# A change to a kernel

A Trainium2 kernel in raw Bass. Each change is traced through the code before it is run; then its result is given, and at the end why.

## The inputs

The reference program's inputs, by name, type and shape:

~~~text
x: float32 [16, 128, 256]
ctx_2048: float32 [16, 128, 256]
mask_BxSx4224_bf0: bool [16, 128, 528]
L0_xattn_wq: float32 [256, 256]
L0_xattn_wk: float32 [256, 256]
L0_xattn_wv: float32 [256, 256]
L0_xattn_wo: float32 [256, 256]
L0_ffn_wa: float32 [256, 16]
L0_ffn_rg: float32 [16, 256, 128]
L0_ffn_rgb: float32 [16, 128]
L0_ffn_rw1: float32 [16, 256, 128]
L0_ffn_rb1: float32 [16, 128]
L0_ffn_rw2: float32 [16, 128, 256]
L0_ffn_rb2: float32 [16, 256]
L0_ffn_sg: float32 [2, 256, 128]
L0_ffn_sgb: float32 [2, 128]
L0_ffn_sw1: float32 [2, 256, 128]
L0_ffn_sb1: float32 [2, 128]
L0_ffn_sw2: float32 [2, 128, 256]
L0_ffn_sb2: float32 [2, 256]
L1_xattn_Wq: float32 [128, 128]
L1_xattn_bq: float32 [128]
L1_xattn_Wk: float32 [32, 128]
L1_xattn_bk: float32 [32]
L1_xattn_Wv: float32 [32, 128]
L1_xattn_bv: float32 [32]
L1_xattn_Wo: float32 [128, 128]
L1_xattn_bo: float32 [128]
L1_ffn_W_up: float32 [1024, 256]
L1_ffn_W_gate: float32 [1024, 256]
L1_ffn_W_down: float32 [256, 1024]
~~~

## The kernel

This version passes the check below. Parts that the changes do not touch are left out, as marked.

~~~python
from contextlib import ExitStack
import numpy as np
import concourse.bass as bass
from concourse import mybir
ALU = mybir.AluOpType
ACT = mybir.ActivationFunctionType
AX = mybir.AxisListType
F32 = mybir.dt.float32
BF16 = mybir.dt.bfloat16
F16 = mybir.dt.float16
U32 = mybir.dt.uint32
I32 = mybir.dt.int32
P = 128
B = 16
D = 256
DB = D // P
GB = 4
NG = B // GB
TOK = GB * P
E = 16
ES = 18
F = 128
DE = 1024
EB = DE // P
H = 16
KV = 4
HD = P // H
T = D
TERMS = 3
ROWS = 48
X_SCALE = 1024.0
SPLIT_TOP = 8192.0
TINY = 1e-12
LN_EPS = 1e-5
QUANT_EPS = 1e-8
THIRDS = 3
ET = ES // THIRDS
CHUNKS = 3 * THIRDS
EW = 6 * D
BLOCKS = 2 * B + E
PAIRS = BLOCKS // 2
SLOTS = BLOCKS * P
SHARED_FIRST = B
UNITS = [("shared", n // 2, n % 2) for n in range(SHARED_FIRST)]
UNITS += [("routed", n, 0) for n in range(PAIRS)]
LAST_ROUTED = SHARED_FIRST + PAIRS - 1
LOADS = [u for u in UNITS if u[0] == "routed" or u[2] == 0]
XT_SLOTS = 6
WS_SLOTS = 4
YO_SLOTS = 3
def load_of(i):
    kind, n, _ = UNITS[i]
    return LOADS.index((kind, n, 0))
SHARED_UNIT = {(n, e): i for i, (kind, n, e) in enumerate(UNITS) if kind == "shared"}
LAST_USER = {load_of(i): i for i in range(len(UNITS))}
ABS_AT = {3: 0, 24: 1, 36: 2}
QUANT_AT = {7: 0, 26: 1, 39: 2}
PAIRS_C = GB // 2
SPG = PAIRS_C * KV
DVE_SPLITS = (0, 1, 3)
# ... lines 61 to 67 stand in the diff
        room = 0 if pauses(s) else STEPS if s > STEPS else min(2, max(0, s - 2 - t))
        at.append(list(range(t, min(t + room, STEPS))))
        t += len(at[-1])
    return at
def front():
    p = [("rows0", 0), ("xt", 0), ("q", 0), ("rows0", 1), ("mags", 0), ("k", 0), ("mags", 1), ("mags", 2), ("s", 0), ("mags", 3)]
    mags = {(0, "v"): (4,), (0, "pt"): (5, 6), (0, "q"): (7, 8)}
    high = {(0, "kv1"): (0,), (1, "pt"): (1,), (1, "k"): (2,), (1, "gates"): (3,), (2, "pt"): (4,), (2, "k"): (5,), (2, "gates"): (6,),
            (3, "pt"): (7,), (3, "route"): (8,)}
    for g in range(NG):
        later = [("xt", g + 1)] if g + 1 < NG else []
        later += [("v", g), ("pt", g)]
        later += [("q", g + 1)] if g + 1 < NG else []
        later += [("rank", g - 2)] if g >= 2 else []
        later += [("xt2", g - 1)] if g else []
        later += [("at", g)]
        later += [("k", g + 1)] if g + 1 < NG else []
        later += [("scales",)] if g == 0 else []
        later += [("route", g - 1)] if g else []
        later += [("o", g)]
        later += [("rows0", g + 2)] if g + 2 < NG else []
        later += [("s", g + 1)] if g + 1 < NG else []
        later += [("rows1", g), ("kv1", g)]
        later += [("gates", g - 1)] if g else []
        for piece in later:
            p += [piece] + [("mags", n) for n in mags.get((g, piece[0]), ())] + [("high", n) for n in high.get((g, piece[0]), ())]
    return p
def experts():
    among = {0: [("route", 3), ("gates", 3)], 2: [("rank", 3), ("turned",), ("total",)], 3: [("starts",)],
             4: [("blocks",)]}
    for g in range(NG):
        among[7 + g] = [("bias2", g)]
    for i, n in ABS_AT.items():
        among.setdefault(i, []).append(("abs", n))
    for i, n in QUANT_AT.items():
        among.setdefault(i, []).append(("quant", n))
    among[0] += [("keys", 0)]
    among[3] += [("allsum", 0)]
    among[8] += [("raw", 1)]
    among[25] = [("allsum", 1)]
    among[27] = [("raw", 2)]
    among[37] = [("allsum", 2)]
    p = [("hidden", 0), ("split", 0), ("hidden", 1), ("split", 1), ("rank", 2), ("xt2", 3)]
    for i in range(len(UNITS)):
        p += [("down", i)]
        if i + 2 < len(UNITS):
            p += [("hidden", i + 2)]
        p += [("evict", i)]
        if i + 2 < len(UNITS):
            p += [("split", i + 2)]
        p += among.get(i, [])
    p += [("gather", 0), ("combine", 0), ("combine", 1), ("rows2", 0), ("gather", 1), ("q1", 0), ("q1", 1), ("q1r", 0), ("q1r", 1),
          ("combine", 2), ("combine", 3), ("rows2", 1), ("q1", 2), ("q1", 3), ("q1r", 2), ("q1r", 3), ("gather", 2), ("gather", 3)]
    return p
def around(s):
    g, o = divmod(s, SPG)
    side = [[], [], [], []]
    if g + 1 < NG:
        t = GB * (g + 1)
        if o == 1:
            for n in range(GB):
                side[n] += [("combine", t + n)]
            side[2] += [("rows2", t // 2)]
        if o == 2:
            side[0] += [("rows2", t // 2 + 1)]
        if o == 3:
            side[0] += [("keys", g + 1)]
            side[1] += [("q1", t)]
            side[2] += [("q1r", t)]
            side[3] += [("q1", t + 1)]
        if o == 4:
            side[0] += [("q1r", t + 1)]
            side[1] += [("q1", t + 2)]
            side[2] += [("q1r", t + 2)]
            side[3] += [("q1", t + 3)]
        if o == 5:
            side[0] += [("q1r", t + 3)]
            side[3] += [("gather", 2 * g + 4), ("gather", 2 * g + 5)] if g + 2 < NG else []
    if g:
        n = 2 * (g - 1)
        if o == 0:
            side[3] += [("inv", n)]
        if o == 1:
            side[3] += [("nd", n)]
        if o == 2 and g < NG:
            side[1] += [("o1", n)]
            side[2] += [("o1s", n)]
        if o == 4:
            side[1] += [("inv", n + 1)]
        if o == 5:
            side[1] += [("nd", n + 1)]
        if o == 6:
            side[1] += [("o1", n + 1)]
            side[2] += [("o1s", n + 1)]
            side[3] += [("rows4", g - 1)]
    if pauses(s):
        if o:
            e = EB * (g - 1)
# ... lines 166 to 172 stand in the diff
            side[1] += [("prod", e + 4), ("ffn", e + 6), ("prod", e + 5)]
            side[2] += [("ffn", e + 7), ("prod", e + 6), ("prod", e + 7)]
            side[3] += [("down4", 2 * g - 4), ("down4", 2 * g - 3), ("down4s", g - 2)]
    return side
def attention():
    p, flushed, last = [], set(), -1
    for s, steps in enumerate(scores()):
        going, side = s < STEPS, around(s)
        tiles = [(t, k) for t in steps for k in range(4)]
        each = len(tiles) // 4
        for n in range(4):
            if n == 1 and s % 2 == 0 and 0 < s <= STEPS:
                p += [("mt", s // 2 - 1)]
            if going:
                p += [("max", KV * s + n)]
            for t, k in tiles[each * n:each * n + each]:
                behind = t > 0 and t - 1 not in flushed
                if behind and k % 2 == 0:
                    p += [("pv", 2 * (t - 1) + k // 2)]
                p += [("st", 4 * t + k)]
                if behind and k == 2:
                    p += [("take", t - 1)]
                last = t
            if pauses(s) and n < 2 and last not in flushed:
                p += [("pv", 2 * last + n)]
                if n:
                    p += [("take", last)]
                    flushed.add(last)
            p += side[n]
# ... lines 202 to 210 stand in the diff
    for n in range(e + EB + 1, e + 2 * EB):
        p += [("ffn", n), ("prod", n - 1)]
    p += [("prod", e + 2 * EB - 1), ("down4", 2 * g), ("down4", 2 * g + 1), ("down4s", g)]
    return p
PIECES = front() + experts() + attention()
BANKS = 8
RINGS = {"main": (0, 1, 2, 3, 4, 5, 6), "max": (0, 1, 2), "st": (3, 4, 5, 6), "pv": (7,)}
def tiles_of(piece):
    what, *n = piece
    n = n[0] if n else 0
    two = [2 * n, 2 * n + 1]
    if what in ("xt", "q", "k", "v", "pt", "at", "xt2"):
        return [(what, m, "main", 1, 1) for m in two]
    if what in ("s", "o"):
        return [(what, m, "main", 1, 2) for m in two]
    if what in ("route", "rank", "turned", "total"):
        return [(what, n, "main", 1, 1)]
    if what == "starts":
        return [(what, n, "main", 1, 2)]
    if what == "blocks":
        return [(what, n, "main", 1, 2)]
    if what == "kv1":
        return [("k1", n, "main", 1, 2), ("v1", n, "main", 1, 1)]
    if what == "hidden":
        parts = 2 if UNITS[n][0] == "routed" else 1
        return [("gate", n, "main", 1, parts), ("up", n, "main", 1, parts)]
    if what == "down":
        return [("down" if UNITS[n][0] == "shared" else "downr", n, "main", 1, 1)]
    if what == "bias2":
        return [("ct", n, "main", 1, 1)] + [("bias2", m, "main", 1, 1) for m in two]
    if what == "q1":
        return [("q1", n, "max", 1, 2)]
    if what == "mt":
        return [("mt", n, "max", 1, 2)]
    if what == "max":
        return [("smax", m, "max", 1, 1) for m in two]
    if what == "st":
        return [("st", n, "st", 2, 1)]
    if what == "pv":
        return [("pv", n // 2, "pv", 1, 1)] if n % 2 == 0 else []
    if what == "o1":
        return [("o1", n, "max", 1, 1)]
    if what == "xt4":
        return [("xt4", m, "st", 1, 1) for m in two]
    if what == "ffn":
        return [("up4", n, "st", 1, 1), ("gate4", n, "st", 1, 1)]
    if what == "down4":
        return [("down4", n, "st", 1, 2)]
    return []
class Ring:
    def __init__(self):
        self.bank, self.full, self.empty, self.parts, self.after, self.counter = {}, {}, {}, {}, {}, {}
        owner, at, filled, emptied = {}, dict.fromkeys(RINGS, 0), {}, {}
        for piece in PIECES:
            for stage, n, ring, size, parts in tiles_of(piece):
                banks = [RINGS[ring][(at[ring] + b) % len(RINGS[ring])] for b in range(size)]
                at[ring] += size
                counter = self.counter[stage] = "tiles" if ring == "main" else stage
                filled[counter] = filled.get(counter, 0) + 1
                emptied[stage] = emptied.get(stage, 0) + parts
                self.bank[stage, n], self.parts[stage, n] = banks[0], parts
                self.full[stage, n], self.empty[stage, n] = filled[counter], emptied[stage]
                self.after[stage, n] = sorted({owner[b] for b in banks if b in owner})
# ... lines 274 to 280 left out
def rope_tables():
    inv = (np.float32(1.0) / np.float32(10000.0) ** (np.arange(0, HD, 2, dtype=np.float32) / np.float32(HD)))
    freq = np.arange(T, dtype=np.float32)[:, None] * inv.astype(np.float32)[None, :]
# ... lines 284 to 288 left out
    return np.ascontiguousarray(np.stack(q + k, axis=1))
def build(nc, a):
    with ExitStack() as ctx:
# ... lines 292 to 336 left out
        cum = sb("cum", [P, NG + 1, E], BF16)
# ... lines 338 to 348 left out
        mhi, mlo = sb("mhi", [32, 4, P], BF16), sb("mlo", [32, 4, P], BF16)
# ... lines 350 to 354 left out
        RW = sb("RW", [P, ES * EW // 2])
# ... lines 356 to 382 left out
        inv = sb("inv", [P, PAIRS_C, 64])
        num, den = (part(RS, 2048 + 1024 * k, 1024).rearrange("p (b k) -> p b k", b=GB) for k in range(2))
        U = [part(r, at, 2048).rearrange("p (h i k) -> p h i k", i=2, h=KV) for r, at in ((RS, 4096), (wqkvo, 0))]
        hlo = part(RS, 6144, 2048, F16).rearrange("p (e k) -> p e k", e=EB)
# ... lines 387 to 392 left out
        QS = [part(r, at, 4096, BF16).rearrange("p (b h k) -> p b h k", b=PAIRS_C, h=H) for r, at in ((xrow, 0), (RW, 4096))]
# ... lines 394 to 396 left out
        hhi = part(RW, 10240, 2048, F16).rearrange("p (e k) -> p e k", e=EB)
# ... lines 398 to 402 left out
        kd = nc.dram_tensor("k_scratch", [NG, TERMS, GB, HD, KV, T], BF16, kind="Internal").ap()
# ... lines 404 to 406 left out
        emptied = {st: sem(f"emptied_{st}") for st in RING.stages}
        x_in, ctx_in, ctxT_in = sems("x_in", NG), sems("ctx_in", 2), sems("ctxT_in", 2)
# ... lines 409 to 420 left out
        k_stored, xd_stored = sems("k_stored", NG), sems("xd_stored", NG)
# ... lines 422 to 432 left out
        m_stacked = sems("m_stacked", 4)
# ... lines 434 to 444 left out
        def empty(stage, n, done=None):
            return emptied[stage], RING.empty[stage, n] - (0 if done is None else RING.parts[stage, n] - done)
        def norm(n, g, count=1):
            return (n // 2 * NG + g) * count
# ... lines 449 to 451 left out
        def split_queries(eng, n):
            g, j = divmod(n, GB)
# ... lines 454 to 469 left out
        def _(sp):
# ... lines 471 to 479 left out
            def load_chunk(c):
                third, m = divmod(c, 3)
# ... lines 482 to 526 left out
            def at(g):
                if g + 2 < NG:
# ... lines 529 to 542 left out
            def kv1(g):
                if g == NG - 1:
# ... lines 545 to 547 left out
                if g + 2 < NG:
# ... lines 549 to 560 left out
            def evict(i):
# ... lines 562 to 566 left out
            def keys(g):
                sp.wait_ge(k_stored[g], 16)
                if g >= 2:
                    sp.wait_ge(*full("st", 4 * (SPG * (g - 1) - 1) + 3))
# ... lines 571 to 574 left out
                for i in range(2):
                    for r, term in enumerate((0, 0, 0, 1, 1, 2)):
                        sp.dma_start(KS[g % 2][64 * i + 8 * r:64 * i + 8 * r + 8, :, :, :].rearrange("d b h k -> d b (h k)"),
                                     kd[g, term].rearrange("(b i) d h k -> i d b (h k)", i=2)[i]).then_inc(k_stacked, 16)
            def q1(n):
                g, j = divmod(n, GB)
                i, p = j % 2, j // 2
                sp.wait_ge(q_split[i], n // 2 + 1)
                if g >= 2:
                    sp.wait_ge(*full("st", 4 * (SPG * (g - 1) - 1) + 3))
                if g:
                    sp.wait_ge(*full("smax", 64 * (g - 1) + 32 * p))
                if n == 0:
                    for k in range(NG):
                        sp.wait_ge(xd_stored[k], 16)
                if g == 0:
                    for r, term in enumerate((0, 1, 2, 0, 1, 0)):
                        at = 64 * i + HD * r
                        sp.dma_start(QS[0][at:at + HD, p, :, :].rearrange("r h k -> r (h k)"), qsplit[:, j, term, :])\
# ... lines 594 to 599 left out
            def stacked_queries(n):
                g, j = divmod(n, GB)
# ... lines 602 to 604 left out
                for r0, count in ((0, 3), (3, 2), (5, 1)):
                    at = 64 * i + HD * r0
                    sp.dma_start(QS[g % 2][at:at + HD * count, p, :, :].rearrange("r h k -> r (h k)"), flat[0:HD * count])\
                        .then_inc(q_stacked[j], 16)
            def take(t):
                if t % KV != KV - 1:
                    return
                g, p = divmod(t // KV, PAIRS_C)
                sp.wait_ge(*empty("pv", t))
                for q in range(KV):
                    sp.dma_start(inv[32 * q:32 * q + 32, p, :], U[p][32 * q + HD:32 * q + HD + 1, :, :, :].rearrange("r h i k -> r (h i k)"))\
                        .then_inc(sums_in[p], 16)
                if g:
                    sp.wait_ge(*full("o1", 2 * (g - 1) + p))
# ... lines 619 to 621 left out
            def inverses(n):
                g, p = divmod(n, PAIRS_C)
                sp.wait_ge(den_inv, n + 1)
                sp.dma_start(ud[n].rearrange("q h i (c k) -> (q h i c) k", k=64), inv[:, p, :]).then_inc(inv_stored, 16)
# ... lines 626 to 634 left out
            does = dict(at=at, kv1=kv1, down=down, evict=evict, keys=keys, q1r=q1, take=take, inv=inverses, down4s=down4)
# ... lines 636 to 638 left out
            sp.wait_ge(stored, 16 * NG)
        @block.gpsimd
        def _(pool):
# ... lines 642 to 687 left out
                pool.tensor_copy(terms[:, 1, :], kres).then_inc(k_step, 1)
                pool.wait_ge(k_step, 3 * g + 3)
                pool.tensor_tensor(terms[:, 2, :], kres, terms[:, 1, :], ALU.subtract).then_inc(k_split, 1)
            def scales():
                pool.wait_ge(mags_done, 12)
                pool.partition_all_reduce(mags_all[:], mags6[:], P, bass.bass_isa.ReduceOp.max).then_inc(mags_full, 1)
            def high(n):
                c = CHUNK_ORDER[n]
                third, m = divmod(c, 3)
                for h in range(2):
                    experts = slice(third * ET + 3 * h, third * ET + 3 * h + 3)
                    pool.wait_ge(w_high, 2 * n + h + 1)
                    pool.tensor_tensor(W_parts[:, experts, m, 1, :], scaled[:, h, :, :], W_parts[:, experts, m, 0, :], ALU.subtract)\
                        .then_inc(w_low, 1)
            def keys(g):
                if g:
                    return
                pool.wait_ge(w_low, 2 * CHUNKS)
                pool.memset(KS[0], 1.0).then_inc(pads, 1)
                pool.wait_ge(k_split, NG)
                pool.memset(KS[1], 1.0).then_inc(pads, 1)
                load_raw(0)
            def load_raw(n):
                if n:
                    pool.wait_ge(tern_done, n)
                else:
                    pool.wait_ge(*full("o", B // 2 - 1))
                pool.dma_start(raw, a[("wup", "wgate", "wdown")[n]]).then_inc(raw_in, 16)
            def blocks():
                pool.wait_ge(placed, 1)
                pool.wait_ge(row_lo, NG)
                pool.wait_ge(xs_zeroed, 16)
                for n in range(2 * B):
                    pool.indirect_dma_start(xs, bass.IndirectOffsetOnAxis(pos[:, n:n + 1], 0), rows[:, n // 2, :], None)\
                        .then_inc(scattered, 16)
            def quant(n):
                pool.wait_ge(abs_sums, n + 1)
                pool.partition_all_reduce(wsum[:, n, 1:2], wsum[:, n, 0:1], P, bass.bass_isa.ReduceOp.add).then_inc(abs_total, 1)
            def gather(n):
                if n >= 2:
                    pool.wait_ge(combined, 2 * (2 * n - 2))
                else:
                    for k in range(YO_SLOTS):
                        pool.wait_ge(y_stored[k], 16 * ((PAIRS - 1 - k) // YO_SLOTS + 1))
                for t in (2 * n, 2 * n + 1):
                    for k in range(2):
                        pool.indirect_dma_start(yk[:, t % GB, k, :], None, ys, bass.IndirectOffsetOnAxis(pos[:, 2 * t + k:2 * t + k + 1], 0))\
                            .then_inc(y_back[n % 2], 16)
            def rows2(n):
                pair = slice(2 * n, 2 * n + 2)
                pool.wait_ge(ln_mv[0], NG + n + 1)
                pool.tensor_scalar(var[0][:, pair], mv[0][:, pair, 1], LN_EPS, None, ALU.add).then_inc(ln_var[0], 1)
                pool.wait_ge(ln_var[0], NG + n + 1)
                pool.tensor_tensor(rstd[0][:, pair], var[0][:, pair], minus_half[:, 0:2], ALU.pow).then_inc(ln_rstd[0], 1)
                if n >= 2:
                    pool.wait_ge(ln_rstd[0], NG + n + 1)
                    normalise_pair(pool, n)
            def nd(n):
                g, p = divmod(n, 2)
                pool.wait_ge(nd_in[p], 32 * KV * (g + 1))
                for j in (2 * p, 2 * p + 1):
                    pool.tensor_tensor(num[:, j, :], num[:, j, :], den[:, j, :], ALU.mult).then_inc(normed, 1)
            def q1(n):
# ... lines 751 to 756 stand in the diff
                e = n % EB
                pool.wait_ge(h_hi, n + 1)
                if e == 0 and n:
# ... lines 760 to 766 stand in the diff
                if (what, *n) == ("rows0", 0):
                    masks()
        @block.scalar
        def _(act):
            def xt(g):
                for d in range(DB):
                    act.wait_ge(*full("xt", 2 * g + d))
                    act.activation(xnT[g % 2][:, d, :], tile("xt", 2 * g + d), ACT.Copy).then_inc(emptied["xt"], 1)
            def q(g):
                for e in range(DB):
                    act.wait_ge(*full("q", 2 * g + e))
                    act.activation(qT[g % 2][:, e, :], tile("q", 2 * g + e), ACT.Copy, scale=1.0 / 16.0).then_inc(emptied["q"], 1)
            def s(g):
                for j in range(GB):
                    n = GB * g + j
                    act.wait_ge(neg_max, n // 2 + 1)
                    act.activation(pr[g % 2][:, j, :], tile("s", n // 2)[:, (j % 2) * D:(j % 2 + 1) * D], ACT.Exp,
                                   bias=nmax[:, n:n + 1], accum_out=rsum[:, n:n + 1]).then_inc(emptied["s"], 1)
            def at(g):
                for n in range(2):
                    act.wait_ge(*full("at", 2 * g + n))
                    if g >= 2 and n == 0:
                        act.wait_ge(row_lo, g - 1)
                        act.wait_ge(base_sum, g - 1)
                    act.activation(atT[g % 2][:, 2 * n:2 * n + 2, :, :].rearrange("p a b c -> p (a b c)"), tile("at", 2 * g + n),
                                   ACT.Copy).then_inc(emptied["at"], 1)
            def rows1(g):
                act.wait_ge(ln_done[1], GB * (g + 1))
                act.activation(rows[:, GB * g:GB * g + GB, 0:D], xn1[g % 2], ACT.Copy, scale=X_SCALE).then_inc(row_hi, 1)
            def xt2(g):
                for d in range(DB):
                    act.wait_ge(*full("xt2", 2 * g + d))
                    act.activation(xnT2[:, d, :], tile("xt2", 2 * g + d), ACT.Copy).then_inc(emptied["xt2"], 1)
            def route(g):
                act.wait_ge(*full("route", g))
                if g:
                    act.wait_ge(gate_step, GATE_STEPS * (g - 1) + 1)
                act.activation(el[:], tile("route", g)[:, 0:GB * E].rearrange("p (b e) -> p b e", b=GB), ACT.Exp, scale=-1.0)\
                    .then_inc(emptied["route"], 1)
            def high(n):
                c = CHUNK_ORDER[n]
                third, m = divmod(c, 3)
                act.wait_ge(scale_step, SCALE_STEPS)
                for h in range(2):
                    experts = slice(third * ET + 3 * h, third * ET + 3 * h + 3)
                    if n:
                        act.wait_ge(w_low, 2 * n + h - 1)
                    act.activation(scaled[:, h, :, :], W_raw[:, experts, m, :], ACT.Copy, scale=sc[:, 4, m:m + 1]).then_inc(w_scaled, 1)
                    act.wait_ge(w_scaled, 2 * n + h + 1)
                    act.activation(W_parts[:, experts, m, 0, :], scaled[:, h, :, :], ACT.Copy).then_inc(w_high, 1)
            def hidden(i):
                kind, n, e = UNITS[i]
                act.wait_ge(*full("gate", i))
                if i >= 2:
                    act.wait_ge(*empty("up", i - 2))
                else:
                    act.wait_ge(scale_step, SCALE_STEPS)
                for b in range(RING.parts["gate", i]):
                    at = slice(0, 2 * P) if kind == "shared" else slice(b * P, (b + 1) * P)
                    if kind == "routed" and n == 0:
                        act.wait_ge(*empty("blocks", 0))
                    bias = gb[:, E + e:E + e + 1] if kind == "shared" else bias_of[:, 2 * n + b:2 * n + b + 1]
                    act.activation(g_sb[:, i % 2, at], tile("gate", i)[:, at], ACT.Gelu, bias=bias, scale=fac[:, 2:3])\
                        .then_inc(emptied["gate"], 1)
            def split(i):
                act.wait_ge(*empty("up", i))
                if i >= 2:
                    act.wait_ge(*full("down" if UNITS[i - 2][0] == "shared" else "downr", i - 2))
                act.activation(yhi[:, i % 2, :], y_sb[:, i % 2, :], ACT.Copy, scale=fac[:, 4:5]).then_inc(y_hi, 1)
            def evict(i):
                kind, n, _ = UNITS[i]
                if kind == "routed":
                    act.wait_ge(*full("downr", i))
                    if n >= YO_SLOTS:
                        act.wait_ge(y_stored[n % YO_SLOTS], 16 * (n // YO_SLOTS))
                    act.activation(yo[:, n % YO_SLOTS, :, :].rearrange("p b k -> p (b k)"), tile("downr", i), ACT.Copy,
                                   scale=fac[:, 6:7]).then_inc(emptied["downr"], 1)
            def bias2(g):
                act.wait_ge(*full("ct", g))
                if g:
                    act.wait_ge(*full("bias2", 2 * g - 1))
                act.activation(combT, tile("ct", g)[0:ES, :], ACT.Copy).then_inc(emptied["ct"], 1)
            def magnitudes(n):
                act.wait_ge(raw_in, 16 * (n + 1))
                act.activation(tern[n][:], raw, ACT.Abs, accum_out=wsum[:, n, 0:1]).then_inc(abs_sums, 1)
            def st(n):
                act.wait_ge(*full("st", n))
                t, k = divmod(n, 4)
                if t:
                    act.wait_ge(weighted, 2 * (t - 1) + k // 2 + 1)
                act.activation(PT[:, k, :, :].rearrange("p i k -> p (i k)"), tile("st", n, 2), ACT.Exp, scale=float(HD) ** -0.5)\
                    .then_inc(emptied["st"], 1)
            def take(t):
                act.wait_ge(weighted, 2 * t + 2)
                g, p = divmod(t // KV, PAIRS_C)
                if t % KV == 0:
                    if g:
                        act.wait_ge(nd_in[p], 32 * KV * g)
                        act.wait_ge(sums_in[p], 16 * KV * g)
                    elif p:
# ... lines 867 to 880 stand in the diff
                    act.activation(xhi[:, d, :], tile("xt4", 2 * g + d), ACT.Copy).then_inc(x_hi, 1)
            def ffn(n):
                e = n % EB
                act.wait_ge(*full("up4", n))
                if n == 0:
                    act.wait_ge(ffn_consts, 7)
# ... lines 887 to 895 stand in the diff
                act.wait_ge(*empty("gate4", n))
                if e == 0 and n:
# ... lines 898 to 904 stand in the diff
        @block.tensor
        def _(pe):
            def done(i, stage):
                i.then_inc(filled[RING.counter[stage]], 1)
            def mm(out, lhsT, rhs, first=True, last=True):
                return pe.matmul(out, lhsT, rhs, start=first, stop=last)
            def room(stage, n):
                for before in RING.after[stage, n]:
                    pe.wait_ge(*empty(*before))
            def transposes(stage, g, ln, x):
                for d in range(DB):
                    room(stage, 2 * g + d)
                    for j in range(GB):
                        if d == 0:
                            pe.wait_ge(ln_done[ln % 2], norm(ln, g, GB) + j + 1)
                        i = pe.transpose(tile(stage, 2 * g + d)[:, j * P:(j + 1) * P], x[:, j, d * P:(d + 1) * P], ident[:])
                    done(i, stage)
            def xt(g):
                if g == 0:
                    pe.wait_ge(consts, 1)
                transposes("xt", g, 0, xn0[g % 2])
            def project(stage, g, w):
                for e in range(DB):
                    room(stage, 2 * g + e)
                    for d in range(DB):
                        i = mm(tile(stage, 2 * g + e), w[:, d, e * P:(e + 1) * P], xnT[g % 2][:, d, :], d == 0, d == DB - 1)
                    done(i, stage)
            def q(g):
                if g == 0:
                    pe.wait_ge(w_attn0, 32)
                pe.wait_ge(*empty("xt", 2 * g + 1))
                project("q", g, wq0)
            def k(g):
                project("k", g, wk0)
            def s(g):
                pe.wait_ge(*empty("q", 2 * g + 1))
                pe.wait_ge(*empty("k", 2 * g + 1))
                pe.wait_ge(ctxT_in[g % 2], 16 * DB * (g // 2 + 1))
                for n in range(2):
                    room("s", 2 * g + n)
                    for j in (2 * n, 2 * n + 1):
                        for e in range(DB):
                            i = mm(tile("s", 2 * g + n)[:, (j % 2) * D:(j % 2 + 1) * D], qT[g % 2][:, e, j * P:(j + 1) * P],
                                   kcat[g % 2][:, e, j, :, :].rearrange("p a b -> p (a b)"), e == 0, e == DB - 1)
                    done(i, "s")
            def v(g):
                if g == 0:
                    pe.wait_ge(w_attn0v, 32)
                for n in range(2):
                    room("v", 2 * g + n)
                    for j in (2 * n, 2 * n + 1):
                        for d in range(DB):
                            i = mm(tile("v", 2 * g + n)[:, (j % 2) * D:(j % 2 + 1) * D], xnT[g % 2][:, d, j * P:(j + 1) * P],
                                   wv0[:, d, :], d == 0, d == DB - 1)
                    done(i, "v")
            def pt(g):
                for n in range(2):
                    room("pt", 2 * g + n)
                    for j in (2 * n, 2 * n + 1):
                        pe.wait_ge(*empty("s", 2 * g + n, j % 2 + 1))
                        for kb in range(2):
                            i = pe.transpose(tile("pt", 2 * g + n)[:, (j % 2) * D + kb * P:(j % 2) * D + (kb + 1) * P],
                                             pr[g % 2][:, j, kb * P:(kb + 1) * P], ident[:])
                    done(i, "pt")
            def at(g):
                pe.wait_ge(ctx_in[g % 2], 16 * (g // 2 + 1))
                pe.wait_ge(*empty("v", 2 * g + 1))
                for n in range(2):
                    room("at", 2 * g + n)
                    pe.wait_ge(*empty("pt", 2 * g + n))
                    for j in (2 * n, 2 * n + 1):
                        for d in range(DB):
                            for kb, w in enumerate((ctx_sb[g % 2], v_sb[g % 2])):
# ... lines 978 to 989 left out
            def kv1(g):
# ... lines 991 to 993 left out
                for r, w in enumerate((wk1, wk1r)):
# ... lines 995 to 1027 left out
            def turned():
                room("turned", 0)
                pe.wait_ge(scale_step, SCALE_STEPS)
                for n, x in enumerate((gb, ubs)):
                    i = pe.transpose(tile("turned", 0)[0:ES, n * P:(n + 1) * P], x[:], ident[:])
                done(i, "turned")
            def totals():
                room("total", 0)
                done(mm(tile("total", 0)[0:E, 0:1], cum[:, NG, :], ones[:, 0:1]), "total")
# ... lines 1037 to 1049 left out
            def hidden(i):
# ... lines 1051 to 1058 left out
                for m, stage in enumerate(("gate", "up")):
                    room(stage, i)
                    for b, w in enumerate(weights(i)):
                        out = tile(stage, i)[:, b * size:(b + 1) * size]
                        for k, (low, rest) in enumerate(((0, 0), (1, 0), (0, 1))):
                            for d in range(DB):
                                at = (2 * m + low) * D + d * F
                                last = mm(out, w[:, at:at + F], XT[slot][:, 2 * rest + d, b * size:(b + 1) * size],
# ... lines 1067 to 1073 left out
            def down(i):
# ... lines 1075 to 1077 left out
                for b in range(2):
                    w = weights(i)[b % len(weights(i))]
                    for k, (y, low) in enumerate(((yhi, 0), (yhi, 1), (ylo, 0))):
# ... lines 1081 to 1083 left out
            def bias2(g):
# ... lines 1085 to 1091 left out
                for n in range(2):
                    room("bias2", 2 * g + n)
                    if n == 0:
                        pe.wait_ge(*empty("ct", g))
                    for j in range(2):
                        i = mm(tile("bias2", 2 * g + n)[:, j * D:(j + 1) * D], combT[:, (2 * n + j) * P:(2 * n + j + 1) * P], b2[:])
                    done(i, "bias2")
            def q1(n):
                g, j = divmod(n, GB)
                room("q1", n)
# ... lines 1102 to 1104 left out
                for r, w in enumerate((wq1, wq1r)):
                    i = mm(tile("q1", n)[:, r * T:(r + 1) * T], w[:], xn3[:, j, :])
                done(i, "q1")
            def maxima(n):
                t, hh = divmod(n, KV)
                g, r = divmod(t, SPG)
                p, kv = divmod(r, KV)
# ... lines 1112 to 1118 left out
                for qb in range(2):
                    for i in range(2):
                        rows48 = slice(64 * i, 64 * i + ROWS)
                        last = mm(tile("smax", 2 * n + i)[:, qb * T:(qb + 1) * T],
                                  QS[g % 2][rows48, p, KV * kv + hh, qb * P:(qb + 1) * P], KS[g % 2][rows48, p, kv, :])
                        if qb:
                            done(last, "smax")
            def mt(n):
                room("mt", n)
                pe.wait_ge(*empty("smax", 16 * n + 15))
                done(pe.transpose(tile("mt", n)[0:32, 0:P], M[:, n % 4, :], ident[:]), "mt")
            def st(n):
                t, k = divmod(n, 4)
                g, r = divmod(t, SPG)
                p, kv = divmod(r, KV)
                kb, hf = divmod(k, 2)
                if k == 0 and kv % 2 == 0:
                    pe.wait_ge(m_stacked[2 * p + kv // 2], 64 * (g + 1))
                room("st", n)
                for i in range(2):
                    rows50 = slice(64 * i, 64 * i + ROWS + 2)
                    last = mm(tile("st", n, 2)[:, i * 512:(i + 1) * 512], KS[g % 2][rows50, p, kv, kb * P:(kb + 1) * P],
                              QS[g % 2][rows50, p, KV * kv + 2 * hf:KV * kv + 2 * hf + 2, :].rearrange("r h k -> r (h k)"))
                done(last, "st")
            def pv(n):
                t, kb = divmod(n, 2)
                g, r = divmod(t, SPG)
                p, kv = divmod(r, KV)
                if kb == 0:
                    room("pv", t)
                if t == 0 and kb == 0:
                    pe.wait_ge(*empty("v1", NG - 1))
                pe.wait_ge(*empty("st", 4 * t + 2 * kb + 1))
                for i in range(2):
                    at = ((2 * (GB * g + 2 * p + i) + kb) * KV + kv) * (HD + 1)
                    for hh in range(KV):
                        last = mm(tile("pv", t)[32 * hh:32 * hh + 32, i * T:(i + 1) * T], Vs[:, at:at + 32],
# ... lines 1156 to 1158 left out
            def o1(n):
                room("o1", n)
                for i in range(2):
                    pe.wait_ge(normed, 2 * n + i + 1)
                    last = mm(tile("o1", n)[:, i * T:(i + 1) * T], wo1[:], num[:, 2 * (n % 2) + i, :])
                done(last, "o1")
            def xt4(g):
                transposes("xt4", g, 3, xn4)
            def ffn(n):
                g, e = divmod(n, EB)
                for k, stage in enumerate(("up4", "gate4")):
                    room(stage, n)
                    if e == 0 and k == 0:
                        pe.wait_ge(*empty("xt4", 2 * g + 1))
                        if n == 0:
                            pe.wait_ge(ffn_consts, 7)
                    for m, x in enumerate((xhi, xlo)):
# ... lines 1176 to 1179 left out
            def down4(m):
                g, n = divmod(m, 2)
                room("down4", m)
                for j in (2 * n, 2 * n + 1):
                    k = 0
                    for h, ready in ((hhi, h_hi), (hlo, h_lo)):
                        for e in range(EB):
                            if n == 0 and j == 0:
                                pe.wait_ge(ready, EB * g + e + 1)
                            i = mm(tile("down4", m)[:, (j % 2) * D:(j % 2 + 1) * D], h[:, e, j * P:(j + 1) * P],
                                   tern[2][:, e * D:(e + 1) * D], k == 0, k == 2 * EB - 1)
                            k += 1
                done(i, "down4")
            does = dict(xt=xt, q=q, k=k, s=s, v=v, pt=pt, at=at, o=o, kv1=kv1, xt2=xt2, route=route, rank=rank, turned=turned,
                        total=totals, starts=starts, blocks=blocks, hidden=hidden, down=down, bias2=bias2, q1=q1, max=maxima,
                        mt=mt, st=st, pv=pv, o1=o1, xt4=xt4, ffn=ffn, down4=down4)
# ... lines 1196 to 1199 left out
        def _(dve):
# ... lines 1201 to 1219 left out
            def rows0(g):
                if g == 0:
                    statistics0(0)
                if g + 1 < NG:
# ... lines 1224 to 1265 left out
            def mags_of(c, first):
                third, m = divmod(c, 3)
                if first:
                    dve.wait_ge(zeroed, 2)
                    dve.wait_ge(w_small, 16 * 11)
                    for n, bias in enumerate((gb, ub)):
# ... lines 1272 to 1276 left out
            def magnitudes(n):
# ... lines 1278 to 1367 left out
            def turned():
                dve.wait_ge(*full("turned", 0))
                dve.wait_ge(base_sum, NG)
# ... lines 1371 to 1378 left out
            def starts():
                dve.wait_ge(*full("starts", 0))
                dve.wait_ge(emptied["rank"], NG)
# ... lines 1382 to 1413 left out
            def copy_weights(n):
                if n % 2 == 0:
                    if n == 0:
                        dve.wait_ge(*empty("blocks", 0, 1))
                        dve.wait_ge(w_low, 2 * CHUNKS)
                        dve.wait_ge(*full("route", NG - 1))
                    _, rows_of[n] = nc.values_load_multi_w_load_instructions(
                        row_of[0:1, 2 * n:2 * n + 4], engines=[mybir.EngineType.DVE], min_val=0, max_val=(E - 1) * EW,
                        skip_runtime_bounds_check_because="a row of owner has one 1 or none: the value is a multiple of EW up to E - 1")
# ... lines 1423 to 1433 left out
            def evict(i):
# ... lines 1435 to 1447 left out
            def bias2(g):
                for n in (2 * g, 2 * g + 1):
                    dve.wait_ge(*full("bias2", n))
# ... lines 1451 to 1453 left out
                    dve.tensor_tensor(at, at, tile("bias2", n), ALU.add).then_inc(emptied["bias2"], 1)
                    last_sum[n] = empty("bias2", n)
# ... lines 1456 to 1482 left out
            def combine(t):
                g, j = divmod(t, GB)
# ... lines 1485 to 1493 left out
                if t % 2:
                    for m in (t - 1, t):
                        dve.wait_ge(ln_stats[0], NG * GB + m + 1)
                        last = dve.bn_aggr(mv[0][:, m, :], stats[0][:, m, :])
                    last.then_inc(ln_mv[0], 1)
            def rows2(n):
                if n < 2:
                    dve.wait_ge(ln_rstd[0], NG + n + 1)
                    dve.wait_ge(ln_mv[0], NG + n + 1)
                    normalise_pair(dve, n)
            def q1(n):
                g, j = divmod(n, GB)
                dve.wait_ge(*full("q1", n))
                if n >= 2:
                    dve.wait_ge(q_step[n % 2], 4 * (n // 2) - 3)
                for r in range(2):
                    dve.scalar_tensor_tensor(out=qr[:, r, j % 2, :], in0=tile("q1", n)[:, r * T:(r + 1) * T], scalar=bq1[:, r:r + 1],
                                             in1=rope[:, r, :], op0=ALU.add, op1=ALU.mult).then_inc(emptied["q1"], 1)
                if n in DVE_SPLITS:
                    dve.wait_ge(*empty("q1", n))
                    split_queries(dve, n)
            def maxima(n):
                t, hh = divmod(n, KV)
                r = t % SPG
                p, kv = divmod(r, KV)
# ... lines 1519 to 1523 left out
            def mt(n):
                g, r = divmod(n, 4)
                dve.wait_ge(*full("mt", n))
                if g:
                    dve.wait_ge(m_stacked[r], 64 * g)
                t = tile("mt", n)[0:32, 0:P]
                dve.tensor_scalar(mhi[:, r, :], t, -1.0, None, ALU.mult).then_inc(emptied["mt"], 1)
                dve.wait_ge(*empty("mt", n, 1))
                dve.scalar_tensor_tensor(out=mlo[:, r, :], in0=t, scalar=-1.0, in1=mhi[:, r, :], op0=ALU.mult, op1=ALU.subtract)\
                    .then_inc(emptied["mt"], 1)
            def inverses(n):
                g, p = divmod(n, PAIRS_C)
                dve.wait_ge(sums_in[p], 16 * KV * (g + 1))
                dve.reciprocal(inv[:, p, :], inv[:, p, :]).then_inc(den_inv, 1)
            def o1(n):
                g, p = divmod(n, 2)
                t = GB * g + 2 * p
                dve.wait_ge(*full("o1", n))
                at = acc[:, t:t + 2, :].rearrange("p b k -> p (b k)")
                dve.scalar_tensor_tensor(out=at, in0=tile("o1", n), scalar=bo1[:, 0:1], in1=at, op0=ALU.add, op1=ALU.add)\
                    .then_inc(emptied["o1"], 1)
                dve.wait_ge(*empty("o1", n))
# ... lines 1546 to 1549 left out
            def rows4(g):
                normalise(3, g, xn4)
            def xt4(g):
                for d in range(DB):
                    dve.wait_ge(x_hi, 2 * g + d + 1)
                    dve.tensor_tensor(xlo[:, d, :], tile("xt4", 2 * g + d), xhi[:, d, :], ALU.subtract).then_inc(emptied["xt4"], 1)
            def ffn(n):
                e = n % EB
# ... lines 1558 to 1571 left out
            does = dict(rows0=rows0, k=k, s=s, v=v, pt=pt, o=o, rows1=rows1, mags=magnitudes, scales=scales, kv1=kv1, gates=gates,
                        rank=rank, turned=turned, total=totals, starts=starts, blocks=blocks, hidden=hidden, split=split, evict=evict,
                        bias2=bias2, quant=quant, combine=combine, rows2=rows2, q1r=q1, max=maxima, mt=mt, inv=inverses, o1s=o1, rows4=rows4,
                        xt4=xt4, prod=ffn, down4s=down4)
# ... lines 1576 to 1578 left out
def layouts(i):
# ... lines 1580 to 1586 left out
    pv = np.arange(P).reshape(KV, KV, HD).transpose(2, 1, 0).reshape(-1)
# ... lines 1588 to 1590 left out
    return {
# ... lines 1592 to 1600 left out
        "bq1": f(np.stack([bq[by_d], bq[turned]], axis=1)),
        "bk1": f(np.tile(np.stack([bk[k_by_d], bk[k_turned]], axis=1), (GB, 1))),
        "bv1": f(i["L1_xattn_bv"][None]), "wo1": f(Wo.T[pv]), "bo1": f(i["L1_xattn_bo"][:, None]),
        "wup": halves(i["L1_ffn_W_up"]), "wgate": halves(i["L1_ffn_W_gate"]),
        "wdown": f(i["L1_ffn_W_down"].T.reshape(EB, P, D).transpose(1, 0, 2).reshape(P, EB * D)),
# ... lines 1606 to 1617 left out
~~~

## The check

Each version is built for the chip and then run in the instruction-level simulator with its race detector on. The run must end, and the outputs must be finite and agree with the reference within bounds. A version can fail by a data race, a semaphore race, a deadlock, NaN or inf, wrong values, a read of memory that it has not written, or a refusal by the build. The simulator fills memory that was never written with NaN and refuses most reads of bytes that still belong to an earlier tile.

## Change 1, to the kernel above

~~~diff
--- before.py
+++ after.py
@@ -61,7 +61,8 @@
 STEPS = NG * SPG
 def pauses(s):
     g, o = divmod(s, SPG)
-    return o == SPG - 1 and 1 <= g <= NG - 2 or o == 0 and 2 <= g <= NG - 1
+    return o == SPG - 1 and 1 <= g <= NG - 1 or o == 0 and 2 <= g <= NG - 1
+LAST_PAUSED = EB * (NG - 2) + 3
 def scores():
     at, t = [], 0
     for s in range(STEPS + 2):
@@ -166,7 +167,7 @@
             side[0] += [("xt4", g - 1)]
             side[1] += [("ffn", e)]
             side[2] += [("ffn", e + 1), ("prod", e), ("ffn", e + 2)]
-            side[3] += [("prod", e + 1), ("ffn", e + 3), ("prod", e + 2)]
+            side[3] += [("prod", e + 1), ("ffn", e + 3), ("prod", e + 2)] + [("prod", e + 3)] * (g == NG - 1)
         else:
             e = EB * (g - 2)
             side[0] += [("ffn", e + 4), ("prod", e + 3), ("ffn", e + 5)]
@@ -202,9 +203,9 @@
             if n == 2 and s % 2 == 0 and 0 < s <= STEPS:
                 p += [("stack", s // 2 - 1)]
     g, e = NG - 1, EB * (NG - 2)
-    p += [("pv", 2 * STEPS - 2), ("pv", 2 * STEPS - 1), ("take", STEPS - 1), ("xt4", g - 1), ("ffn", e), ("ffn", e + 1), ("prod", e),
-          ("ffn", e + 2), ("prod", e + 1), ("o1", 2 * g), ("o1s", 2 * g), ("inv", 2 * g + 1)]
-    for n in range(e + 3, e + EB):
+    p += [("pv", 2 * STEPS - 2), ("pv", 2 * STEPS - 1), ("take", STEPS - 1), ("ffn", e + 4),
+          ("ffn", e + 5), ("prod", e + 4), ("o1", 2 * g), ("o1s", 2 * g), ("inv", 2 * g + 1)]
+    for n in range(e + 6, e + EB):
         p += [("ffn", n), ("prod", n - 1)]
     p += [("prod", e + EB - 1), ("nd", 2 * g + 1), ("down4", 2 * g - 2), ("o1", 2 * g + 1), ("down4", 2 * g - 1), ("o1s", 2 * g + 1),
           ("rows4", g), ("down4s", g - 1), ("xt4", g), ("ffn", e + EB)]
@@ -751,6 +752,14 @@
                 if n not in DVE_SPLITS:
                     pool.wait_ge(*empty("q1", n))
                     split_queries(pool, n)
+            def stack(n):
+                g, r = divmod(n, 4)
+                for i in range(2):
+                    for k, rest in enumerate((mhi, mlo)):
+                        pool.wait_ge(*empty("mt", n, k + 1))
+                        row = 64 * i + ROWS + k
+                        pool.dma_start(QS[g % 2][row:row + 1, r // 2, 8 * (r % 2):8 * (r % 2) + 8, :].rearrange("r h k -> r (h k)"),
+                                      rest[16 * i:16 * i + 16, r, :]).then_inc(m_stacked[r], 16)
             def rows4(g):
                 normalise(3, g)
             def ffn(n):
@@ -760,7 +769,7 @@
                     pool.wait_ge(*full("down4", 2 * (n // EB) - 1))
                 pool.tensor_tensor(hlo[:, e, :], h_sb[:, e % 2, :], hhi[:, e, :], ALU.subtract).then_inc(h_lo, 1)
             does = dict(rows0=rows0, rows1=rows1, kv1=kv1, scales=scales, high=high, keys=keys, blocks=blocks, raw=load_raw, allsum=quant, gather=gather,
-                        rows2=rows2, nd=nd, q1r=q1, rows4=rows4, ffn=ffn)
+                        rows2=rows2, nd=nd, q1r=q1, stack=stack, rows4=rows4, ffn=ffn)
             for what, *n in PIECES:
                 if what in does:
                     does[what](*n)
@@ -867,14 +876,6 @@
                         act.wait_ge(tern_done, 3)
                 act.activation(U[p][:, t % KV, :, :], tile("pv", t).rearrange("p (i k) -> p i k", i=2), ACT.Copy)\
                     .then_inc(emptied["pv"], 1)
-            def stack(n):
-                g, r = divmod(n, 4)
-                for i in range(2):
-                    for k, rest in enumerate((mhi, mlo)):
-                        act.wait_ge(*empty("mt", n, k + 1))
-                        row = 64 * i + ROWS + k
-                        act.dma_start(QS[g % 2][row:row + 1, r // 2, 8 * (r % 2):8 * (r % 2) + 8, :].rearrange("r h k -> r (h k)"),
-                                      rest[16 * i:16 * i + 16, r, :]).then_inc(m_stacked[r], 16)
             def xt4(g):
                 for d in range(DB):
                     act.wait_ge(*full("xt4", 2 * g + d))
@@ -887,9 +888,9 @@
                 if n >= 2:
                     act.wait_ge(*empty("gate4", n - 2))
                 act.activation(s_sb[:, e % 2, :], tile("up4", n), ACT.Silu, scale=ffn_c[:, 0:1]).then_inc(emptied["up4"], 1)
-                if e:
+                if e and n - 1 != LAST_PAUSED:
                     hidden_hi(n - 1)
-                if e == EB - 1:
+                if e == EB - 1 or n == LAST_PAUSED:
                     hidden_hi(n)
             def hidden_hi(n):
                 e = n % EB
@@ -898,7 +899,7 @@
                     act.wait_ge(*full("down4", 2 * (n // EB) - 1))
                 act.activation(hhi[:, e, :], h_sb[:, e % 2, :], ACT.Copy).then_inc(h_hi, 1)
             does = dict(xt=xt, q=q, s=s, at=at, rows1=rows1, xt2=xt2, route=route, high=high, hidden=hidden, split=split,
-                        evict=evict, bias2=bias2, abs=magnitudes, st=st, take=take, stack=stack, xt4=xt4, ffn=ffn)
+                        evict=evict, bias2=bias2, abs=magnitudes, st=st, take=take, xt4=xt4, ffn=ffn)
             for what, *n in PIECES:
                 if what in does:
                     does[what](*n)
~~~

### Trace

1. The hunks in order.
   - `pauses`: the `o == SPG - 1` case now reaches `g = NG - 1`, so s = 31 pauses; `LAST_PAUSED` = 8·2+3 = 19 is new.
   - `around`: `("prod", e + 3)` is added to side[3] when g = 3.
   - The tail of `attention`: `xt4 2`, `ffn 16..19` and `prod 16..19` leave; the tail starts at `ffn 20`.
   - Pool gains `stack`: DMAs into `QS` rows 48–49 and 112–113, with `m_stacked` and waits on `emptied["mt"]`. Its `does` table is extended.
   - ScalarE loses `stack` with its four `empty("mt")` waits.
   - ScalarE `ffn`: `hidden_hi(19)` is issued at `ffn 19` and skipped at `ffn 20`. Its `does` table drops `stack`.

2. Schedule by hand. SPG = 8, NG = 4, STEPS = 32. Steps s run 0..33. Away from pauses, `min(2, s - 2 - t)` gives t = 0 at s = 3. At s = 30, t ends at 28. Step s = 31 now has room 0. At s = 32 (`pauses(32)`: g = 4, false) room = min(2, 30−28) = 2, tiles 28 and 29. At s = 33 room = STEPS, tiles 30 and 31. All 32 tiles appear once.

3. Does the flush at s = 31 break `pv`/`take`? `last` = 27, so n = 0 adds `pv 54`, n = 1 adds `pv 55` and `take 27`, and 27 joins `flushed`. At s = 32, t = 28 finds t−1 flushed, so there is no second take. Tiles 29, 30 and 31 take 28, 29 and 30; the tail takes 31. Each once.

4. Are FFN pieces complete? s = 31 has e = 8·2 = 16: `xt4 2`, `ffn 16..19`, `prod 16..19`. The tail gives `ffn 20`, `ffn 21`, `prod 20`, then n = 22, 23 with `prod 21, 22`, then `prod 23`. None is doubled or missing. `rows4 2` comes at s = 30 (`o == 6`, g−1 = 2), before `xt4 2`.

5. PSUM ring "st" (banks 3–6). Step 31 adds 2 + 4·2 = 10 banks, even, so `st` pairs still start at bank 3 or 5. `st` tiles at s = 32 reuse banks of ffn 18 and 19; `room` waits on their `gate4` empties. `prod 18` and the added `prod 19` are issued at s = 31, so PE waits only on earlier pieces. Within the pause, ffn 18 reuses ffn 16's banks, after `prod 16` in side[2].

6. Can Pool now deadlock? Pool's `ffn(n)` does `pool.wait_ge(h_hi, n + 1)`, and ScalarE normally makes `h_hi` for n only at `ffn(n+1)`. Pool can therefore hold at a piece until a later one, and a `stack` queued behind it could be needed by that later one.
   - Middle trip, s = 15 and 16: ffn 0..3 at s = 15 (odd, no stack). Pool at `ffn 3` needs ScalarE's `ffn 4`, in side[0] of s = 16. Both steps have room 0, so no `st` lies between. `p += side[n]` precedes the line for `stack`, so `stack 7` follows side[2], after `ffn 7`. ffn 7 has e = 7 and issues its own `hidden_hi`, after `prod 7`, which VectorE does without the stack.
   - Last trip: `ffn 19` at s = 31 would wait for `ffn 20` in the tail, after st 28..31. st 30 needs `stack 15` (s = 32), queued behind Pool's `ffn 19`: a cycle. The line `if e == EB - 1 or n == LAST_PAUSED:` breaks it: ScalarE gives h_hi = 20 at `ffn 19`.

7. Does that early `hidden_hi(19)` itself hang? ScalarE waits `empty("gate4", 19)`, from VectorE's `prod 19`. That writes the `h_sb` half last used by 17; h_hi 18 came at ScalarE's `ffn 18`, and Pool's `ffn 17` follows from it. No link goes back to ScalarE's present instruction. At `ffn 20`, n−1 = 19 is skipped, so h_hi stays one increment per n in order: 19, 20, 21. VectorE's exact waits in `prod` are left out; these dependences are the ones the buffers imply.

8. Other Pool waits ahead of a stack. `rows2`, `q1r`, `nd` and `gather` name pieces already issued: nd 5 at s = 29 follows inv 5 at s = 28; gathers at o = 5 follow combines at o = 1; q1r(t+2) at o = 4 precedes `stack` in that step. nd 6 at s = 33 follows inv 6 at s = 32, whose sums come from `take 27`, flushed at s = 31. `split_queries`' inner waits are not printed.

9. Is the stack in time and counted? `st` waits `m_stacked[2p + kv//2]` ≥ 64(g+1). One stack is 2·2 DMAs of 16 = 64, full increments only. stack 0 is at s = 2, st 0 at s = 3; stack 14 at s = 30, st for t = 28 at s = 32; stack 15 at s = 32, t = 30 at s = 33.

10. Does the moved DMA lose an order? ScalarE used to stand after `full("st")` of old groups, which covered rows 48–49 of `QS[g % 2]` against group g−2's reads. Pool has no such wait in `stack`. For g = 2 the chain is: sp `q1` waits `full("st", 31)`, stacks `QS`, PE maxima consume the stacked queries, VectorE empties smax, PE `mt` waits `empty("smax", 16n+15)`, VectorE writes `mhi`/`mlo`, Pool waits `empty("mt", n, k+1)`. PE also issued those st before mt, and the Trainium skill's PSUM page says matmuls complete in program order. Closed. The q_stacked wait in `maxima` lies in omitted lines, but PE order alone carries it.

11. First use of `QS[0]` (xrow) and `QS[1]` (RW): sp writes the neighbouring rows after its `xd_stored` waits, and stack follows PE's mt, itself after PE's expert matmuls. The source's reuse is guarded by VectorE's `m_stacked[r]` ≥ 64g. ScalarE loses its mt waits, but its `st` gets the same order through PE's `m_stacked`.

12. Operand legality: bf16 SBUF to SBUF, no transpose or cast, 16×128 elements into one row of 2048. The skill's DMA page lets GpSimd issue plain copies; repeating the shape mismatch keeps 2048 = 2048 elements. Destination partitions come from dim 0 only.

13. Buffers of the earlier ffn 16..19: `hlo` at RS 6144–8192 clears U[0] at 4096–6144; `hhi` at RW 10240–12288 clears QS[1] at 4096–8192. s = 15 used the same parity beside group 1. `hidden_hi(16)` and Pool's `ffn 16` wait `full("down4", 3)`, issued at s = 24.

14. Weighing: the riskiest new access is Pool's `stack` queued behind `ffn 19`; `n == LAST_PAUSED` with `prod 19` at s = 31 closes it. The `QS` overwrite closes through mt. No fault follows from the printed lines; a pass is forecast, with residual risk in unseen waits.

Verdict before the run: it passes the check (chance of passing: 80 in 100).

### Result

The version passed the check.

## Why change 1 passed

A near version deadlocked:

~~~text
DeadlockException: Deadlock detected!
simulate(): machine quiescent with 6 timeline(s) still parked — deadlock:
  Core 0: PE waits for PL, PL waits for ACT, ACT waits for PE.
  Core 0: PE is stuck at I-6785 (EventSemaphore, just before kernel.py:910): m_stacked3 (Sem242) is 192 and must be >= 256. PL I-1349 (DMACopy, kernel.py:760) would add 16, but comes 1 instruction after I-1347, where PL is stuck; 3 more instructions would add to it.
  Core 0: PL is stuck at I-1347 (TensorTensor, kernel.py:769): h_hi (Sem252) is 19 and must be >= 20. ACT I-2513 (Activation, kernel.py:899) would add 1, but comes 22 instructions after I-2480, where ACT is stuck; 12 more instructions would add to it.
[cut]
~~~

From that version to this one:

~~~diff
--- before.py
+++ after.py
@@ -63,4 +63,5 @@
     g, o = divmod(s, SPG)
     return o == SPG - 1 and 1 <= g <= NG - 1 or o == 0 and 2 <= g <= NG - 1
+LAST_PAUSED = EB * (NG - 2) + 3
 def scores():
     at, t = [], 0
@@ -888,7 +889,7 @@
                     act.wait_ge(*empty("gate4", n - 2))
                 act.activation(s_sb[:, e % 2, :], tile("up4", n), ACT.Silu, scale=ffn_c[:, 0:1]).then_inc(emptied["up4"], 1)
-                if e:
+                if e and n - 1 != LAST_PAUSED:
                     hidden_hi(n - 1)
-                if e == EB - 1:
+                if e == EB - 1 or n == LAST_PAUSED:
                     hidden_hi(n)
             def hidden_hi(n):
~~~

The change moves `stack` onto Pool, whose queue also holds `ffn`, and `ffn(n)` begins with `pool.wait_ge(h_hi, n + 1)`. ScalarE normally gives that count for n only inside `ffn(n + 1)`. At the new pause, s = 31, the last FFN piece is 19. `ffn 20` stands in the tail, behind the `st` pieces of tiles 28 to 31, and tiles 30 and 31 need `stack 15`, which Pool reaches only after its `ffn 19`.

The line that keeps this open is `if e == EB - 1 or n == LAST_PAUSED:`, which makes ScalarE issue `hidden_hi(19)` within `ffn 19`. `if e and n - 1 != LAST_PAUSED:` stops a second one at `ffn 20`, and `prod 19` in side[3] supplies the `gate4` count it waits for.

The near version lacks these two conditions, and its message shows the cycle. PE waits for `m_stacked3` at 192, needing 256, that is 64(g+1) for g = 3. The missing increments sit behind Pool's TensorTensor, stuck with `h_hi` at 19, needing 20. ScalarE, which would add it 22 instructions later, waits for PE. The deciding rule, an in-order queue held by a wait whose increment lies behind that queue's own later work, comes from the code and the message.

On a chip. No chip run of this version is shown, and a pass in the simulator leaves that open.

The trace in hindsight. The forecast was right. Step 6 decided it: it derived the cycle through `ffn 19`, `stack 15` and `st` of tile 30, which the near version's message confirms. Step 10's contrast, that Pool "has no such wait", is sound; its longer chain passes through left-out lines of `maxima`, but, as the step says, PE order alone carries it. Step 8 rests on unprinted waits in `split_queries`, and step 7 on the unprinted body of VectorE's `ffn`. The pass settles the doubts of steps 7 and 8 in the simulator only.

To carry over. When DMA issues move to another engine's in-order queue, check each wait already on that queue: its increment must not depend, through other engines, on the moved DMAs queued behind it.
